# A change to a kernel

A Trainium2 kernel in Tile. Each change is traced through the code before it is run; then its result is given, and at the end why.

## The inputs

The reference program's inputs, by name, type and shape:

~~~text
x: float32 [2, 512, 64, 32]
L0_conv_Wq: float32 [576, 512]
L0_conv_Wk: float32 [576, 512]
L0_conv_Wv: float32 [512, 512]
L0_conv_Wout: float32 [512, 512]
L0_conv_bout: float32 [512]
L1_attn_Wqkv: float32 [512, 1536]
L1_attn_Wout: float32 [512, 512]
L1_attn_bout: float32 [512]
L1_attn_conv_w: float32 [8, 1, 33, 1]
L1_ffn_qidx: int32 [512, 512]
L1_ffn_scales: float32 [4096]
L1_ffn_W: float32 [512, 512]
~~~

## The kernel

This version passes the check below. Parts that the changes do not touch are left out, as marked.

~~~python
from contextlib import ExitStack
import numpy as np
import concourse.bass as bass
import concourse.tile as tile
from concourse import bass_isa, mybir
from concourse._compat import with_exitstack
from concourse.masks import make_identity
F32 = mybir.dt.float32
I32 = mybir.dt.int32
AF = mybir.ActivationFunctionType
ALU = mybir.AluOpType
AX = mybir.AxisListType
P = 128
B, C, H, W = 2, 512, 64, 32
S = H * W
KC = C // P
HEADS, D = 8, 64
NPAIR = HEADS // 2
TB = 512
NTB = S // TB
NST = S // P
LM, POOL = 256, S // 256
PINV_ITERS = 6
KER, HALO = 33, 16
BANDW = P + 2 * HALO + 2 * (P - HALO)
# ... lines 26 to 49 left out
    done=None,
):
    nc = tc.nc
    dram = ctx.enter_context(tc.tile_pool(name="dram", bufs=1, space=bass.MemoryType.DRAM))
    const = ctx.enter_context(tc.tile_pool(name="const", bufs=1))
    small = ctx.enter_context(tc.tile_pool(name="small", bufs=4))
    ps = ctx.enter_context(tc.tile_pool(name="ps", bufs=2, space=bass.MemoryType.PSUM))
    if done is None:
        x1_d = dram.tile([B, C, S], F32, name="x1_d")
        xh_d = dram.tile([B, C, S], F32, name="xh_d")
    else:
        x1_d, xh_d, pooled, pooled_ctx = done
    band_d = dram.tile([HEADS, P * (BANDW + 1)], F32, name="band_d")
    ident = const.tile([P, P], F32, name="ident")
    make_identity(nc, ident)
    mean_w = const.tile([P, P], F32, name="mean_w")
    nc.vector.memset(mean_w, 1.0 / C)
    eps = const.tile([P, 1], F32, name="eps")
    nc.vector.memset(eps, 1e-5)
    b0_sb = const.tile([P, KC], F32, name="b0_sb")
    nc.sync.dma_start(b0_sb, b0)
    b1_sb = const.tile([P, KC], F32, name="b1_sb")
    nc.sync.dma_start(b1_sb, b1)
    def chunked(ap):
        return ap.rearrange("(k p) n -> p k n", p=P)
    def sc_bank(name):
        return ps.tile([P, 512], F32, tag="sc", name=name, bufs=4)
    def pt_bank(name):
        return ps.tile([P, 512], F32, tag="pt", name=name, bufs=2)
    def ms_bank(name):
        return ps.tile([P, 512], F32, tag="ms", name=name, bufs=2)
    def evacuate(i, dst, src):
        if i % 2 == 0:
            nc.vector.tensor_copy(dst, src)
        else:
            nc.scalar.copy(dst, src)
    def weights_of(pool, q_ap, k_ap, n, name):
        p = pool.tile([P, n], F32, tag="p", name=f"p_{name}")
        nch = n // 512
        mx = small.tile([P, nch], F32, tag="mx", name=f"mx_{name}")
# ... lines 90 to 95 left out
        nm = small.tile([P, 1], F32, tag="nm", name=f"nm_{name}")
# ... lines 97 to 100 left out
    def values_of(pool, p, n, v_of, o_ap, name):
        nch = n // P
        pT = pool.tile([P, nch, P], F32, tag="pT", name=f"pT_{name}")
# ... lines 104 to 109 left out
        av = ms_bank(f"av_{name}")
        for c in range(nch):
            nc.tensor.matmul(av[:, : D + 1], lhsT=pT[:, c, :], rhs=v_of(c), start=c == 0, stop=c == nch - 1)
        rs = small.tile([P, 1], F32, tag="rs", name=f"rs_{name}")
        nc.vector.reciprocal(rs, av[:, D : D + 1])
        nc.vector.tensor_scalar(o_ap, av[:, :D], rs, None, ALU.mult)
    def into_columns(o, dst, name):
        ot = ms_bank(f"ot_{name}")
        nc.tensor.transpose(ot[:, :P], o, ident)
        nc.scalar.copy(dst, ot[:, :P])
    def layer_norm(pool, xb, name):
# ... lines 121 to 123 left out
        xn = pool.tile([P, KC, TB], F32, tag="xn", name=f"xn_{name}", bufs=2)
# ... lines 125 to 127 left out
        for k in range(KC):
            sq = pool.tile([P, TB], F32, tag="sq", name=f"sq_{name}_{k}", bufs=2)
            nc.scalar.activation(sq, xn[:, k, :], AF.Square)
            nc.tensor.matmul(var, lhsT=mean_w, rhs=sq, start=k == 0, stop=k == KC - 1)
        rstd = pool.tile([P, TB], F32, tag="rstd", name=f"rstd_{name}", bufs=2)
        nc.scalar.activation(rstd, var, AF.Sqrt, bias=eps, scale=1.0)
# ... lines 134 to 137 left out
    def project(w_of, r_of, nk, dst, scale, i, name):
        pp = sc_bank(f"pp_{name}")
        for k in range(nk):
            nc.tensor.matmul(pp, lhsT=w_of(k), rhs=r_of(k), start=k == 0, stop=k == nk - 1)
        if scale != 1.0:
            nc.scalar.mul(dst, pp, scale)
        else:
            evacuate(i, dst, pp)
    def project_values(pool, x_of, w_of, name):
        v = pool.tile([P, NST, 2, D + 1], F32, tag="v", name=f"v_{name}", bufs=1)
# ... lines 148 to 175 left out
    if done is None:
        pooled_ctx = ExitStack()
        pooled_pool = pooled_ctx.enter_context(tc.tile_pool(name="pooled", bufs=1, side="right"))
        pooled = [pooled_pool.tile([P, KC, LM], F32, name=f"pooled{b}") for b in range(B)]
        with ExitStack() as a_ctx:
            w0 = a_ctx.enter_context(tc.tile_pool(name="w0", bufs=1))
            xpool = a_ctx.enter_context(tc.tile_pool(name="xb0", bufs=5))
            qopool = a_ctx.enter_context(tc.tile_pool(name="qo0", bufs=NPAIR))
            kvpool = a_ctx.enter_context(tc.tile_pool(name="kv0", bufs=1))
            ppool = a_ctx.enter_context(tc.tile_pool(name="p0", bufs=2))
            lnpool = a_ctx.enter_context(tc.tile_pool(name="ln0", bufs=2))
            def load_x(b):
                tiles = []
                for t in range(NTB):
                    xb = xpool.tile([P, KC, TB], F32, tag="xb", name=f"x0_{b}_{t}")
                    nc.sync.dma_start(xb, chunked(x[b])[:, :, t * TB : (t + 1) * TB])
                    tiles.append(xb)
                return tiles
            wq_sb = w0.tile([P, KC + 1, C], F32, name="wq_sb")
            wk_sb = w0.tile([P, KC + 1, C], F32, name="wk_sb")
# ... lines 196 to 199 left out
            emb_sb = w0.tile([P, S], F32, name="emb_sb")
# ... lines 201 to 203 left out
            wv_sb = w0.tile([P, KC, C], F32, name="wv_sb")
            nc.sync.dma_start(wv_sb, chunked(wv0))
            wo0_sb = w0.tile([P, NPAIR, C], F32, name="wo0_sb")
            nc.sync.dma_start(wo0_sb, chunked(wo0))
            for b in range(B):
                if b:
                    xbs = load_x(b)
                qos = []
                for hp in range(NPAIR):
                    cols = slice(hp * P, (hp + 1) * P)
                    qo = qopool.tile([P, S], F32, tag="qo", name=f"qo0_{b}_{hp}")
                    kT = kvpool.tile([P, S], F32, tag="kT", name=f"kT0_{b}_{hp}")
                    qos.append(qo)
                    for t in range(NTB):
                        toks = slice(t * TB, (t + 1) * TB)
                        for w_sb, dst, scale, kind in ((wq_sb, qo, D**-0.5, "q"), (wk_sb, kT, 1.0, "k")):
                            project(
                                lambda k: w_sb[:, k, cols],
                                lambda k: xbs[t][:, k, :] if k < KC else emb_sb[:, toks],
                                KC + 1, dst[:, toks], scale, 0, f"{kind}0_{b}_{hp}_{t}",
                            )
                    v = project_values(
                        kvpool, lambda t: xbs[t], lambda k: wv_sb[:, k, cols], f"0_{b}_{hp}"
                    )
                    def second(i, p, o):
                        qt, h = divmod(i, 2)
                        name = f"0_{b}_{hp}_{qt}_{h}"
                        values_of(ppool, p, S, lambda c: v[:, c, h, :], o[:, h * D : (h + 1) * D], name)
                        if h == 1:
                            into_columns(o, qo[:, qt * P : (qt + 1) * P], name)
                    pending, o = None, None
                    for i in range(2 * NST):
                        qt, h = divmod(i, 2)
                        rows = slice(h * D, (h + 1) * D)
                        if h == 0:
                            o = small.tile([P, P], F32, tag="o", name=f"o0_{b}_{hp}_{qt}", bufs=3)
                        p = weights_of(
                            ppool, qo[rows, qt * P : (qt + 1) * P], kT[rows, :], S, f"0_{b}_{hp}_{qt}_{h}"
                        )
                        if pending is not None:
                            second(*pending)
                        pending = (i, p, o)
                    second(*pending)
                for t in range(NTB):
                    toks = slice(t * TB, (t + 1) * TB)
                    xb = xbs[t]
                    residual_projection(wo0_sb, b0_sb, qos, t, xb, f"0_{b}_{t}")
# ... lines 251 to 253 left out
                    nc.vector.tensor_reduce(
                        pooled[b][:, :, t * (TB // POOL) : (t + 1) * (TB // POOL)],
                        xn.rearrange("p k (m l) -> p k m l", l=POOL),
                        AX.X,
                        ALU.add,
                    )
    keep = ctx.enter_context(tc.tile_pool(name="keep", bufs=1))
    qL = [[keep.tile([P, LM], F32, name=f"qL{b}_{hp}") for hp in range(NPAIR)] for b in range(B)]
    kL = [[keep.tile([P, LM], F32, name=f"kL{b}_{hp}") for hp in range(NPAIR)] for b in range(B)]
    zT_all = keep.tile([P, B * HEADS, 2, LM], F32, name="zT_all")
    band = keep.tile([P, HEADS, BANDW], F32, name="band")
    mT = keep.tile([P, KC, C], F32, name="mT")
    def load_qkv(pool, hp, n, name):
        w = pool.tile([P, KC, n, P], F32, tag="wqkv", name=f"w1_{name}", bufs=2)
        for j in range(n):
            lo = j * HEADS * D + hp * P
            nc.sync.dma_start(w[:, :, j, :], chunked(wqkv[:, lo : lo + P]))
        return w
    with ExitStack() as b_ctx:
        with tc.tile_pool(name="bandrow", bufs=1) as brow:
            rows = brow.tile([P, HEADS, BANDW + 1], F32, name="rows")
            nc.vector.memset(rows, 0.0)
            nc.sync.dma_start(
                rows[:, :, P - HALO : P - HALO + KER], convr.partition_broadcast(P)
            )
            for h in range(HEADS):
                nc.sync.dma_start(band_d[h].rearrange("(p q) -> p q", q=BANDW + 1), rows[:, h, :])
            for h in range(HEADS):
                nc.sync.dma_start(
                    band[:, h, :], band_d[h][: P * BANDW].rearrange("(p q) -> p q", q=BANDW)
                )
        bp = b_ctx.enter_context(tc.tile_pool(name="b1", bufs=1))
        wff_sb = bp.tile([P, KC, C], F32, name="wff_sb")
        nc.sync.dma_start(wff_sb, chunked(wffT))
        sc_sb = bp.tile([P, KC, C // 64], F32, name="sc_sb")
        nc.sync.dma_start(sc_sb, scales)
        wl = bp.tile([P, KC, C], F32, name="wl")
        for k in range(KC):
            qi = bp.tile([P, C], I32, tag="qi", name=f"qi{k}", bufs=1)
            nc.sync.dma_start(qi, qidx[k * P : (k + 1) * P, :])
            qf = bp.tile([P, C], F32, tag="qf", name=f"qf{k}", bufs=2)
            nc.vector.tensor_copy(qf, qi)
            hit = bp.tile([P, C], F32, tag="hit", name=f"neg{k}", bufs=2)
            nc.vector.tensor_scalar(hit, qf, 0.0, float(len(NF4)), ALU.is_lt, ALU.mult)
            nc.vector.tensor_tensor(qf, qf, hit, ALU.add)
            nc.vector.tensor_scalar(qf, qf, 0.0, float(len(NF4) - 1), ALU.max, ALU.min)
            nc.vector.tensor_scalar(wl[:, k, :], qf, 0.0, NF4[0], ALU.is_equal, ALU.mult)
            for i, level in enumerate(NF4):
                if i and level:
                    hit = bp.tile([P, C], F32, tag="hit", name=f"hit{k}_{i}", bufs=2)
                    nc.vector.tensor_scalar(hit, qf, float(i), level, ALU.is_equal, ALU.mult)
                    nc.gpsimd.tensor_tensor(wl[:, k, :], wl[:, k, :], hit, ALU.add)
            for j in range(C // 64):
                blk = wl[:, k, j * 64 : (j + 1) * 64]
                nc.vector.tensor_scalar(blk, blk, sc_sb[:, k, j : j + 1], None, ALU.mult)
        eye = {}
        for val in (7.0, 13.0, 15.0):
            e = bp.tile([P, 2, LM], F32, name=f"eye{int(val)}")
            nc.vector.memset(e, 0.0)
            for k in range(2):
                nc.vector.tensor_scalar(e[:, k, k * P : (k + 1) * P], ident, val, None, ALU.mult)
            eye[val] = e
        X = [bp.tile([P, 2, LM], F32, name=f"X{i}") for i in range(B * HEADS)]
        rsum = bp.tile([P, B * HEADS, 2], F32, name="rsum")
        cmax = bp.tile([P, B * HEADS], F32, name="cmax")
        for hp in range(NPAIR):
            w = load_qkv(bp, hp, 2, f"b_{hp}")
            for b in range(B):
# ... lines 322 to 331 left out
                for h in range(2):
                    idx = b * HEADS + 2 * hp + h
                    rows_h = slice(h * D, (h + 1) * D)
                    sc = sc_bank(f"sc2_{idx}").rearrange("p (t n) -> p t n", n=LM)
                    for t in range(2):
                        nc.tensor.matmul(
                            sc[:, t, :],
                            lhsT=qL[b][hp][rows_h, t * P : (t + 1) * P],
                            rhs=kL[b][hp][rows_h, :],
                            start=True, stop=True,
                        )
                    nm = small.tile([P, 2], F32, tag="nm2", name=f"nm2_{idx}")
                    nc.vector.tensor_reduce(nm, sc, AX.X, ALU.max, negate=True)
                    for t in range(2):
                        nc.scalar.activation(
                            X[idx][:, t, :], sc[:, t, :], AF.Exp, bias=nm[:, t : t + 1], scale=1.0
                        )
                    rs = small.tile([P, 2], F32, tag="rs2", name=f"rs2_{idx}")
                    nc.vector.tensor_reduce(rs, X[idx], AX.X, ALU.add)
                    nc.vector.reciprocal(rs, rs)
                    for t in range(2):
                        nc.vector.tensor_scalar(
                            X[idx][:, t, :], X[idx][:, t, :], rs[:, t : t + 1], None, ALU.mult
                        )
                    nc.vector.tensor_reduce(rsum[:, idx, :], X[idx], AX.X, ALU.add)
                    cs = ms_bank(f"cs_{idx}")
                    for t in range(2):
# ... lines 359 to 362 left out
        rm = bp.tile([P, 1], F32, name="rm")
        nc.vector.tensor_reduce(rm, rsum.rearrange("p a b -> p (a b)"), AX.X, ALU.max)
        rall = bp.tile([P, 1], F32, name="rall")
        nc.gpsimd.partition_all_reduce(rall, rm, P, bass_isa.ReduceOp.max)
        zs = bp.tile([P, 1], F32, name="zs")
        nc.vector.tensor_reduce(zs, cmax, AX.X, ALU.max)
        nc.vector.tensor_scalar(zs, zs, float(C), rall, ALU.mult, ALU.mult)
        nc.vector.tensor_scalar(zs, zs, 1e-12, None, ALU.add)
        nc.vector.reciprocal(zs, zs)
        GRP = 4
        def product(lhsT, rhs, name):
            pr = sc_bank(f"pr_{name}").rearrange("p (t n) -> p t n", n=LM)
            for t in range(2):
                for k in range(2):
                    nc.tensor.matmul(
                        pr[:, t, :], lhsT=lhsT[:, k, t * P : (t + 1) * P], rhs=rhs[:, k, :],
                        start=k == 0, stop=k == 1,
                    )
            return pr
        def transposed(src, tag, name):
            tp = pt_bank(f"tp_{name}").rearrange("p (t n) -> p t n", n=LM)
            for r in range(2):
                for c in range(2):
                    nc.tensor.transpose(tp[:, c, r * P : (r + 1) * P], src[:, r, c * P : (c + 1) * P], ident)
            dst = bp.tile([P, 2, LM], F32, tag=tag, name=f"{tag}_{name}", bufs=GRP)
            nc.scalar.copy(dst, tp)
            return dst
        def minus(val, pr, tag, name):
            dst = bp.tile([P, 2, LM], F32, tag="m", name=f"{tag}_{name}", bufs=GRP + 2)
            nc.vector.scalar_tensor_tensor(dst, pr, -1.0, eye[val], ALU.mult, ALU.add)
            return dst
        for g in range(B * HEADS // GRP):
# ... lines 395 to 397 left out
            for n, i in enumerate(ids):
                z.append(bp.tile([P, 2, LM], F32, tag="z", name=f"z_{i}", bufs=GRP))
                nc.vector.tensor_scalar(z[n], xT[n], zs, None, ALU.mult)
                zT.append(bp.tile([P, 2, LM], F32, tag="zT", name=f"zT_{i}", bufs=GRP))
                nc.vector.tensor_scalar(zT[n], X[i], zs, None, ALU.mult)
            for it in range(PINV_ITERS):
                nm_ = [f"{i}_{it}" for i in ids]
                a, m = [], []
                for n in range(GRP):
                    pr = product(xT[n], z[n], f"a{nm_[n]}")
                    a.append(bp.tile([P, 2, LM], F32, tag="a", name=f"a_{nm_[n]}", bufs=GRP))
# ... lines 409 to 413 left out
                if it < PINV_ITERS - 1:
                    for n in range(GRP):
                        pr = product(zT[n], m[n], f"z{nm_[n]}")
                        z[n] = bp.tile([P, 2, LM], F32, tag="z", name=f"z_{nm_[n]}", bufs=GRP)
                        nc.vector.tensor_scalar(z[n], pr, 0.25, None, ALU.mult)
                    zT = [transposed(z[n], "zT", nm_[n]) for n in range(GRP)]
                else:
                    for n, i in enumerate(ids):
                        pr = product(m[n], zT[n], f"z{nm_[n]}")
                        nc.vector.tensor_scalar(zT_all[:, i], pr, 0.25, None, ALU.mult)
        for m in range(KC):
            mp = sc_bank(f"mp_{m}")
# ... lines 426 to 432 left out
    xhpool = ctx.enter_context(tc.tile_pool(name="xh", bufs=NTB))
    qopool = ctx.enter_context(tc.tile_pool(name="qo1", bufs=NPAIR))
    for b in range(B):
        xhs = []
        for t in range(NTB):
            xh = xhpool.tile([P, KC, TB], F32, tag="xh", name=f"xh_{b}_{t}")
            nc.sync.dma_start(xh, chunked(xh_d[b])[:, :, t * TB : (t + 1) * TB])
            xhs.append(xh)
        qos = []
        with ExitStack() as c_ctx:
            w1 = c_ctx.enter_context(tc.tile_pool(name=f"w1_{b}", bufs=2))
            kvpool = c_ctx.enter_context(tc.tile_pool(name=f"kv1_{b}", bufs=1))
            ppool = c_ctx.enter_context(tc.tile_pool(name=f"p1_{b}", bufs=2))
            for hp in range(NPAIR):
                w = load_qkv(w1, hp, 3, f"c_{b}_{hp}")
                qo = qopool.tile([P, S], F32, tag="qo", name=f"qo1_{b}_{hp}")
                kT = kvpool.tile([P, S], F32, tag="kT", name=f"kT1_{b}_{hp}")
                qos.append(qo)
                for j, (dst, scale, kind) in enumerate(((qo, D**-0.5, "q"), (kT, 1.0, "k"))):
                    for t in range(NTB):
                        project(
                            lambda k: w[:, k, j, :], lambda k: xhs[t][:, k, :], KC,
                            dst[:, t * TB : (t + 1) * TB], scale, 0, f"{kind}1_{b}_{hp}_{t}",
                        )
                v = project_values(kvpool, lambda t: xhs[t], lambda k: w[:, k, 2, :], f"1_{b}_{hp}")
                y = kvpool.tile([P, 2, 2, D], F32, tag="y", name=f"y_{b}_{hp}", bufs=2)
                def second3(i, p):
                    h, t = divmod(i, 2)
                    values_of(ppool, p, S, lambda c: v[:, c, h, :], y[:, h, t, :], f"3_{b}_{hp}_{i}")
                pending = None
                for i in range(4):
                    h, t = divmod(i, 2)
                    rows_h = slice(h * D, (h + 1) * D)
                    p = weights_of(
                        ppool, qL[b][hp][rows_h, t * P : (t + 1) * P], kT[rows_h, :], S, f"3_{b}_{hp}_{i}"
                    )
                    if pending is not None:
                        second3(*pending)
                    pending = (i, p)
                second3(*pending)
                u = kvpool.tile([P, 2, 2, D + 1], F32, tag="u", name=f"u_{b}_{hp}", bufs=2)
                nc.gpsimd.memset(u[:, :, :, D : D + 1], 1.0)
# ... lines 475 to 485 left out
                def first1(i):
                    p = ppool.tile([P, 2, 2, LM], F32, tag="p", name=f"p1_{b}_{hp}_{i}")
                    nm = small.tile([P, 2, 2], F32, tag="nm4", name=f"nm1_{b}_{hp}_{i}")
                    for h in range(2):
                        rows_h = slice(h * D, (h + 1) * D)
                        sc = sc_bank(f"sc1_{b}_{hp}_{i}_{h}").rearrange("p (t n) -> p t n", n=LM)
                        for t in range(2):
                            st = 2 * i + t
                            nc.tensor.matmul(
                                sc[:, t, :], lhsT=qo[rows_h, st * P : (st + 1) * P],
                                rhs=kL[b][hp][rows_h, :], start=True, stop=True,
                            )
                        nc.vector.tensor_reduce(nm[:, h, :], sc, AX.X, ALU.max, negate=True)
                        for t in range(2):
                            nc.scalar.activation(
# ... lines 501 to 503 left out
                def second1(i, p):
                    pT = ppool.tile([P, 2, 2, 2, P], F32, tag="pT", name=f"pT1_{b}_{hp}_{i}")
# ... lines 506 to 511 left out
                    for t in range(2):
                        st = 2 * i + t
                        name = f"1_{b}_{hp}_{st}"
                        acc = ms_bank(f"acc_{name}")
                        av = acc[:, : 2 * (D + 1)].rearrange("p (h d) -> p h d", h=2)
                        conv = acc[:, 256 : 256 + P]
                        near = [c for c in (st - 1, st, st + 1) if 0 <= c < NST]
                        for h in range(2):
                            for c in near:
# ... lines 521 to 527 left out
                        for h in range(2):
                            for c in range(2):
                                nc.tensor.matmul(
                                    av[:, h, :], lhsT=pT[:, h, t, c, :], rhs=u[:, h, c, :],
                                    start=c == 0, stop=c == 1,
                                )
                        o = small.tile([P, P], F32, tag="o", name=f"o_{name}", bufs=3)
                        nc.scalar.copy(o, conv)
                        rs = small.tile([P, 2, 1], F32, tag="rs3", name=f"rs_{name}")
                        nc.vector.reciprocal(rs, av[:, :, D : D + 1])
                        for h in range(2):
                            oh = o[:, h * D : (h + 1) * D]
                            nc.vector.scalar_tensor_tensor(
                                oh, av[:, h, :D], rs[:, h, :], oh, ALU.mult, ALU.add
                            )
                        into_columns(o, qo[:, st * P : (st + 1) * P], name)
                pending = None
                for i in range(NST // 2):
                    p = first1(i)
                    if pending is not None:
                        second1(*pending)
                    pending = (i, p)
                second1(*pending)
        with ExitStack() as d_ctx:
            w2 = d_ctx.enter_context(tc.tile_pool(name=f"w2_{b}", bufs=1))
            xpool = d_ctx.enter_context(tc.tile_pool(name=f"xb1_{b}", bufs=3))
            lnpool = d_ctx.enter_context(tc.tile_pool(name=f"ln1_{b}", bufs=2))
            wo1_sb = w2.tile([P, NPAIR, C], F32, name=f"wo1_sb{b}")
            nc.sync.dma_start(wo1_sb, chunked(wo1))
            for t in range(NTB):
                toks = slice(t * TB, (t + 1) * TB)
                xb = xpool.tile([P, KC, TB], F32, tag="xb", name=f"x1_{b}_{t}")
                nc.sync.dma_start(xb, chunked(x1_d[b])[:, :, toks])
                residual_projection(wo1_sb, b1_sb, qos, t, xb, f"1_{b}_{t}")
                xn = layer_norm(lnpool, xb, f"1_{b}_{t}")
                for m in range(KC):
                    fp = sc_bank(f"fp_{b}_{t}_{m}")
                    for k in range(KC):
                        nc.tensor.matmul(
                            fp, lhsT=mT[:, k, m * P : (m + 1) * P], rhs=xn[:, k, :],
                            start=k == 0, stop=k == KC - 1,
                        )
                    nc.vector.tensor_tensor(xb[:, m, :], fp, xb[:, m, :], ALU.add)
                nc.gpsimd.dma_start(chunked(out[b])[:, :, toks], xb)
SAFE = 60.0
@with_exitstack
def layer0(
    ctx: ExitStack,
    tc: tile.TileContext,
    x: bass.AP,
    freq: bass.AP,
    time: bass.AP,
    wq0: bass.AP,
    wk0: bass.AP,
    wv0: bass.AP,
# ... lines 583 to 588 left out
):
    nc = tc.nc
    const = ctx.enter_context(tc.tile_pool(name="const0", bufs=1))
    small = ctx.enter_context(tc.tile_pool(name="small0", bufs=2))
    ps = ctx.enter_context(tc.tile_pool(name="ps0", bufs=2, space=bass.MemoryType.PSUM))
    wpool = ctx.enter_context(tc.tile_pool(name="wf0", bufs=1))
    xpool = ctx.enter_context(tc.tile_pool(name="xf0", bufs=NTB))
    epool = ctx.enter_context(tc.tile_pool(name="ef0", bufs=1))
    qopool = ctx.enter_context(tc.tile_pool(name="qof0", bufs=NPAIR + 1))
    kvpool = ctx.enter_context(tc.tile_pool(name="kvf0", bufs=2))
    ppool = ctx.enter_context(tc.tile_pool(name="pf0", bufs=4))
    apool = ctx.enter_context(tc.tile_pool(name="af0", bufs=2))
    lpool = ctx.enter_context(tc.tile_pool(name="lf0", bufs=1))
    def chunked(ap):
        return ap.rearrange("(k p) n -> p k n", p=P)
    def bank(name):
        return ps.tile([P, 512], F32, tag="pp", name=name)
    mean_w = const.tile([P, P], F32, name="mean_wf")
    nc.vector.memset(mean_w, 1.0 / C)
    ones = const.tile([P, D], F32, name="ones_f")
    nc.vector.memset(ones, 1.0)
    halves = const.tile([P, P], F32, name="halves_f")
    nc.vector.memset(halves, 0.0)
    nc.vector.memset(halves[:D, :D], 1.0)
    nc.vector.memset(halves[D:, D:], 1.0)
    eps = const.tile([P, 1], F32, name="eps_f")
    nc.vector.memset(eps, 1e-5)
    b0_sb = const.tile([P, KC], F32, name="b0_f")
    nc.sync.dma_start(b0_sb, b0)
    bound = const.tile([P, B * NPAIR], F32, name="bound0")
    femb = const.tile([32, H], F32, name="femb")
    nc.sync.dma_start(femb, freq)
    temb = const.tile([32, W], F32, name="temb")
    nc.sync.dma_start(temb, time)
    w_sb, we = {}, {}
    for kind, w in (("q", wq0), ("k", wk0)):
        w_sb[kind] = wpool.tile([P, KC, C], F32, name=f"w{kind}_f")
        nc.sync.dma_start(w_sb[kind], chunked(w[:C, :]))
        we[kind] = wpool.tile([32, 2, C], F32, name=f"we{kind}_f")
        nc.sync.dma_start(we[kind], w[C:, :].rearrange("(s p) n -> p s n", p=32))
    def load_x(b):
        tiles = []
        for t in range(NTB):
            xb = xpool.tile([P, KC, TB], F32, tag="xb", name=f"xf_{b}_{t}")
            nc.sync.dma_start(xb, chunked(x[b])[:, :, t * TB : (t + 1) * TB])
            tiles.append(xb)
        return tiles
    xbs = load_x(0)
    wv_sb = wpool.tile([P, KC, C], F32, name="wv_f")
    nc.sync.dma_start(wv_sb, chunked(wv0))
    wo_sb = wpool.tile([P, NPAIR, C], F32, name="wo_f")
    nc.sync.dma_start(wo_sb, chunked(wo0))
    class Heads:
        def __init__(self, b, hp, xbs):
            self.b, self.hp, self.xbs = b, hp, xbs
            self.name = f"f0_{b}_{hp}"
        def units(self):
            cols = slice(self.hp * P, (self.hp + 1) * P)
            xbs = self.xbs
            self.q = qopool.tile([P, S], F32, tag="qo", name=f"q_{self.name}")
            self.k = kvpool.tile([P, S], F32, tag="k", name=f"k_{self.name}")
            self.v = kvpool.tile([P, NST, P], F32, tag="v", name=f"v_{self.name}")
            def embedded(kind):
                fp = bank(f"fp_{kind}_{self.name}")
                nc.tensor.matmul(fp[:, :H], lhsT=we[kind][:, 0, cols], rhs=femb, start=True, stop=True)
                nc.tensor.matmul(fp[:, H : H + W], lhsT=we[kind][:, 1, cols], rhs=temb, start=True, stop=True)
                ft = small.tile([P, H + W], F32, tag="ft", name=f"ft_{kind}_{self.name}")
                nc.vector.tensor_copy(ft, fp[:, : H + W])
                e = epool.tile([P, H, W], F32, tag="e", name=f"e_{kind}_{self.name}")
                nc.gpsimd.tensor_tensor(
                    e,
                    ft[:, :H].unsqueeze(2).to_broadcast([P, H, W]),
                    ft[:, H:].unsqueeze(1).to_broadcast([P, H, W]),
                    ALU.add,
                )
                return e.rearrange("p h w -> p (h w)")
            def project(kind, dst, e, t):
                toks = slice(t * TB, (t + 1) * TB)
                pp = bank(f"pp_{kind}_{self.name}_{t}")
                for k in range(KC):
                    nc.tensor.matmul(
                        pp, lhsT=w_sb[kind][:, k, cols], rhs=xbs[t][:, k, :], start=k == 0, stop=k == KC - 1
                    )
                nc.vector.tensor_tensor(dst[:, toks], pp, e[:, toks], ALU.add)
            def values(t):
                vp = bank(f"vp_{self.name}_{t}")
                for j in range(4):
                    for k in range(KC):
                        nc.tensor.matmul(
                            vp[:, j * P : (j + 1) * P],
                            lhsT=xbs[t][:, k, j * P : (j + 1) * P],
                            rhs=wv_sb[:, k, cols],
                            start=k == 0,
                            stop=k == KC - 1,
                        )
                nc.scalar.copy(self.v[:, 4 * t : 4 * t + 4, :], vp.rearrange("p (j d) -> p j d", d=P))
            for kind, dst in (("q", self.q), ("k", self.k)):
                e = embedded(kind)
                yield
                for t in range(NTB):
                    project(kind, dst, e, t)
                    yield
            for t in range(NTB):
                values(t)
                yield
            big = small.tile([P, 2], F32, tag="big", name=f"big_{self.name}")
            for i, m in enumerate((self.q, self.k)):
                nc.vector.tensor_reduce(big[:, i : i + 1], m, AX.X, ALU.max, apply_absolute_value=True)
            i = self.b * NPAIR + self.hp
            nc.vector.tensor_tensor(bound[:, i : i + 1], big[:, :1], big[:, 1:], ALU.mult)
            yield
        N_UNITS = 15
    def summed(a, name):
        s = ppool.tile([P, 2, TB], F32, tag="p", name=f"s_{name}")
        nc.gpsimd.tensor_tensor(s, a[:, :2, :], a[:, 2:, :], ALU.add)
        nc.gpsimd.tensor_tensor(s[:, 0, :], s[:, 0, :], s[:, 1, :], ALU.add)
        return s[:, 0, :]
    def finish_units(b, oTs):
        for t in range(NTB):
            toks = slice(t * TB, (t + 1) * TB)
            name = f"f0_{b}_{t}"
            xb = lpool.tile([P, KC, TB], F32, tag="xr", name=f"xr_{name}")
            nc.sync.dma_start(xb, chunked(x[b])[:, :, toks])
            for m in range(KC):
                yp = bank(f"yp_{name}_{m}")
                for k in range(NPAIR):
                    nc.tensor.matmul(
# ... lines 716 to 721 left out
                nc.vector.scalar_tensor_tensor(
                    xb[:, m, :], yp, b0_sb[:, m : m + 1], xb[:, m, :], ALU.add, ALU.add
                )
                yield
            nc.gpsimd.dma_start(chunked(x1_d[b])[:, :, toks], xb)
            total = summed(xb, f"x{name}")
            mean = bank(f"mean_{name}")
            nc.tensor.matmul(mean, lhsT=mean_w, rhs=total, start=True, stop=True)
            xn = lpool.tile([P, KC, TB], F32, tag="xn", name=f"xn_{name}")
            nc.vector.tensor_tensor(
                xn, xb, mean.unsqueeze(1).to_broadcast([P, KC, TB]), ALU.subtract
            )
            yield
            sq = ppool.tile([P, 2, TB], F32, tag="p", name=f"sq_{name}")
            sq2 = ppool.tile([P, 2, TB], F32, tag="p", name=f"sq2_{name}")
            nc.gpsimd.tensor_tensor(sq, xn[:, :2, :], xn[:, :2, :], ALU.mult)
            nc.gpsimd.tensor_tensor(sq2, xn[:, 2:, :], xn[:, 2:, :], ALU.mult)
            nc.gpsimd.tensor_tensor(sq, sq, sq2, ALU.add)
            var = bank(f"var_{name}")
            for j in range(2):
                nc.tensor.matmul(var, lhsT=mean_w, rhs=sq[:, j, :], start=j == 0, stop=j == 1)
            rstd = apool.tile([P, TB], F32, tag="rstd", name=f"rstd_{name}", bufs=1)
            nc.scalar.activation(rstd, var, AF.Sqrt, bias=eps, scale=1.0)
            nc.vector.reciprocal(rstd, rstd)
            nc.gpsimd.tensor_tensor(
                xn, xn, rstd.unsqueeze(1).to_broadcast([P, KC, TB]), ALU.mult
            )
            nc.gpsimd.dma_start(chunked(xh_d[b])[:, :, toks], xn)
            nc.vector.tensor_reduce(
                pooled[b][:, :, t * (TB // POOL) : (t + 1) * (TB // POOL)],
                xn.rearrange("p k (m l) -> p k m l", l=POOL),
                AX.X,
                ALU.add,
            )
            yield
    N_FINISH = NTB * (KC + 2)
    def attention(hd, filler, n_filler):
        steps = [(t, c) for t in range(NTB) for c in range(NST)]
        av, acc, done = None, None, 0
        def scores(t, c):
            sc = ps.tile([P, 2, TB], F32, tag="sc", name=f"sc_{hd.name}_{t}_{c}")
            for h in range(2):
                rows = slice(h * D, (h + 1) * D)
                nc.tensor.matmul(
                    sc[:, h, :],
                    lhsT=hd.k[rows, c * P : (c + 1) * P],
                    rhs=hd.q[rows, t * TB : (t + 1) * TB],
                    start=True,
                    stop=True,
                )
            p = ppool.tile([P, 2, TB], F32, tag="p", name=f"p_{hd.name}_{t}_{c}")
            nc.scalar.activation(p, sc, AF.Exp, scale=D**-0.5)
            return p
        pending = None
        first = None
        for i in range(len(steps) + 1):
            p = scores(*steps[i]) if i < len(steps) else None
            if pending is not None:
                (t, c), pp = pending
                if c == 0:
                    av = ps.tile([P, TB], F32, tag="av", name=f"av_{hd.name}_{t}")
                    acc = apool.tile([P, 2, TB], F32, tag="acc", name=f"acc_{hd.name}_{t}")
                for h in range(2):
                    half = slice(h * D, (h + 1) * D)
                    nc.tensor.matmul(
                        av[half, :], lhsT=hd.v[:, c, half], rhs=pp[:, h, :], start=c == 0, stop=c == NST - 1
                    )
                if c == 0:
                    first = pp
                else:
                    nc.vector.tensor_tensor(acc, first if c == 1 else acc, pp, ALU.add)
                if c == NST - 1:
                    rs = bank(f"rs_{hd.name}_{t}")
                    for h in range(2):
                        nc.tensor.matmul(
                            rs[h * D : (h + 1) * D, :], lhsT=ones, rhs=acc[:, h, :], start=True, stop=True
                        )
                    rinv = apool.tile([P, TB], F32, tag="rinv", name=f"rinv_{hd.name}_{t}", bufs=1)
                    nc.vector.reciprocal(rinv, rs)
                    nc.vector.tensor_tensor(hd.q[:, t * TB : (t + 1) * TB], av, rinv, ALU.mult)
            pending = (steps[i], p) if p is not None else None
            while done * len(steps) < n_filler * (i + 1) and next(filler, filler) is not filler:
                done += 1
        for _ in filler:
            pass
    def chain(*gens):
        for g in gens:
            yield from g
    todo = [(b, hp) for b in range(B) for hp in range(NPAIR)]
    cur = Heads(0, 0, xbs)
    for _ in cur.units():
# ... lines 813 to 815 left out
    for n, (b, hp) in enumerate(todo):
        nxt, fillers, n_fill = None, [], 0
        if n + 1 < len(todo):
            nb, nhp = todo[n + 1]
            if nb != b:
                xbs = load_x(nb)
            nxt = Heads(nb, nhp, xbs)
        if finish is not None:
            fillers.append(finish)
            n_fill += N_FINISH
            finish = None
        if nxt is not None:
            fillers.append(nxt.units())
            n_fill += Heads.N_UNITS
# ... lines 830 to 835 left out
    for _ in finish:
        pass
    bp = bank("bp_f0")
    nc.tensor.matmul(bp[:, : B * NPAIR], lhsT=halves, rhs=bound, start=True, stop=True)
    ok = small.tile([P, B * NPAIR], F32, name="ok_f0")
    nc.vector.tensor_scalar(ok, bp[:, : B * NPAIR], D**-0.5, SAFE, ALU.mult, ALU.is_lt)
    oks = small.tile([P, 1], F32, name="oks_f0")
    nc.vector.tensor_reduce(oks, ok, AX.X, ALU.min)
    nc.vector.tensor_scalar(oks, oks, -1.0, 1.0, ALU.mult, ALU.add)
    nc.gpsimd.partition_all_reduce(bad, oks, P, bass_isa.ReduceOp.max)
@with_exitstack
def conv_attn_hybrid(
    ctx: ExitStack,
    tc: tile.TileContext,
    x: bass.AP,
    emb: bass.AP,
    freq: bass.AP,
    time: bass.AP,
    wq0: bass.AP,
    wk0: bass.AP,
# ... lines 856 to 859 left out
):
    nc = tc.nc
    dram = ctx.enter_context(tc.tile_pool(name="dram_f", bufs=1, space=bass.MemoryType.DRAM))
    keep = ctx.enter_context(tc.tile_pool(name="keep_f", bufs=1))
    x1_d = dram.tile([B, C, S], F32, name="x1_fd")
    xh_d = dram.tile([B, C, S], F32, name="xh_fd")
    bad = keep.tile([P, 1], F32, name="bad")
    bad_i = keep.tile([P, 1], I32, name="bad_i")
    pooled_ctx = ExitStack()
    pooled_pool = pooled_ctx.enter_context(tc.tile_pool(name="pooled_f", bufs=1, side="right"))
    pooled = [pooled_pool.tile([P, KC, LM], F32, name=f"pooled_f{b}") for b in range(B)]
    layer0(tc, x, freq, time, wq0, wk0, wv0, wo0, b0, x1_d, xh_d, pooled, bad)
    nc.vector.tensor_copy(bad_i, bad)
    general = (x, emb, wq0, wk0, wv0, wo0, b0) + rest
    general_path(tc, *general, done=(x1_d, xh_d, pooled, pooled_ctx))
    again = nc.values_load(bad_i[:1, :1])
    with tc.If(again > 0):
        general_path(tc, *general)
def _embedding():
# ... lines 879 to 883 left out
    ln_x = ln_x.reshape(H, nf).T * np.arange(1, nf + 1, dtype=f)[:, None]
    freq = np.stack([np.cos(ln_x), np.sin(ln_x)], axis=1).reshape(2 * nf, H)
    nt = 16
    k = np.arange(0, nt, dtype=f) + f(0.5)
    xs = np.arange(0, nt * W, dtype=f).reshape(W, nt).T
    theta = k[:, None] * xs / f(W * nt) * f(6.283185307179586)
    time = np.stack([np.cos(theta), np.sin(theta)], axis=1).reshape(2 * nt, W)
    return np.concatenate([np.repeat(freq, W, axis=1), np.tile(time, (1, H))], axis=0).astype(f)
def _layout(i):
    per_partition = lambda a: a.reshape(KC, P, -1).transpose(1, 0, 2)
    emb = _embedding()
    return {
        "x": i["x"].reshape(B, C, S),
        "emb": emb,
        "freq": emb[:32, ::W],
        "time": emb[32:, :W],
        "wq0": i["L0_conv_Wq"],
        "wk0": i["L0_conv_Wk"],
# ... lines 902 to 912 left out
def kernel(**inputs):
# ... lines 914 to 917 left out
    for name, a in _layout({k: np.asarray(v) for k, v in inputs.items()}).items():
        a = np.ascontiguousarray(a)
        arrays[f"in_{name}_dram"] = a
        args.append(
            nc.dram_tensor(f"in_{name}_dram", a.shape, mybir.dt.from_np(a.dtype), kind="ExternalInput").ap()
        )
    args.append(nc.dram_tensor("out_0_dram", (B, C, S), F32, kind="ExternalOutput").ap())
# ... lines 925 to 929 left out
~~~

## The check

Each version is built for the chip and then run in the instruction-level simulator with its race detector on. The run must end, and the outputs must be finite and agree with the reference within bounds. A version can fail by a data race, a semaphore race, a deadlock, NaN or inf, wrong values, a read of memory that it has not written, or a refusal by the build. The simulator fills memory that was never written with NaN and refuses most reads of bytes that still belong to an earlier tile. Tile gives a tile its slot at its first write; tiles of one tag take their slots in the order in which the code first writes them, while other ready work may be reordered; a deadlock over slots is found when the kernel is built.

## Change 1, to the kernel above

~~~diff
--- before.py
+++ after.py
@@ -570,6 +570,7 @@
                     nc.vector.tensor_tensor(xb[:, m, :], fp, xb[:, m, :], ALU.add)
                 nc.gpsimd.dma_start(chunked(out[b])[:, :, toks], xb)
 SAFE = 60.0
+GROUP = 2
 @with_exitstack
 def layer0(
     ctx: ExitStack,
@@ -596,7 +597,7 @@
     epool = ctx.enter_context(tc.tile_pool(name="ef0", bufs=1))
     qopool = ctx.enter_context(tc.tile_pool(name="qof0", bufs=NPAIR + 1))
     kvpool = ctx.enter_context(tc.tile_pool(name="kvf0", bufs=2))
-    ppool = ctx.enter_context(tc.tile_pool(name="pf0", bufs=4))
+    ppool = ctx.enter_context(tc.tile_pool(name="pf0", bufs=5))
     apool = ctx.enter_context(tc.tile_pool(name="af0", bufs=2))
     lpool = ctx.enter_context(tc.tile_pool(name="lf0", bufs=1))
     def chunked(ap):
@@ -616,16 +617,16 @@
     b0_sb = const.tile([P, KC], F32, name="b0_f")
     nc.sync.dma_start(b0_sb, b0)
     bound = const.tile([P, B * NPAIR], F32, name="bound0")
-    femb = const.tile([32, H], F32, name="femb")
-    nc.sync.dma_start(femb, freq)
-    temb = const.tile([32, W], F32, name="temb")
-    nc.sync.dma_start(temb, time)
+    emb_sb = const.tile([64, H + W], F32, name="emb_f")
+    nc.vector.memset(emb_sb, 0.0)
+    nc.sync.dma_start(emb_sb[:32, :H], freq)
+    nc.sync.dma_start(emb_sb[32:, H:], time)
     w_sb, we = {}, {}
     for kind, w in (("q", wq0), ("k", wk0)):
         w_sb[kind] = wpool.tile([P, KC, C], F32, name=f"w{kind}_f")
         nc.sync.dma_start(w_sb[kind], chunked(w[:C, :]))
-        we[kind] = wpool.tile([32, 2, C], F32, name=f"we{kind}_f")
-        nc.sync.dma_start(we[kind], w[C:, :].rearrange("(s p) n -> p s n", p=32))
+        we[kind] = wpool.tile([64, C], F32, name=f"we{kind}_f")
+        nc.sync.dma_start(we[kind], w[C:, :])
     def load_x(b):
         tiles = []
         for t in range(NTB):
@@ -650,8 +651,7 @@
             self.v = kvpool.tile([P, NST, P], F32, tag="v", name=f"v_{self.name}")
             def embedded(kind):
                 fp = bank(f"fp_{kind}_{self.name}")
-                nc.tensor.matmul(fp[:, :H], lhsT=we[kind][:, 0, cols], rhs=femb, start=True, stop=True)
-                nc.tensor.matmul(fp[:, H : H + W], lhsT=we[kind][:, 1, cols], rhs=temb, start=True, stop=True)
+                nc.tensor.matmul(fp[:, : H + W], lhsT=we[kind][:, cols], rhs=emb_sb, start=True, stop=True)
                 ft = small.tile([P, H + W], F32, tag="ft", name=f"ft_{kind}_{self.name}")
                 nc.vector.tensor_copy(ft, fp[:, : H + W])
                 e = epool.tile([P, H, W], F32, tag="e", name=f"e_{kind}_{self.name}")
@@ -740,7 +740,7 @@
             var = bank(f"var_{name}")
             for j in range(2):
                 nc.tensor.matmul(var, lhsT=mean_w, rhs=sq[:, j, :], start=j == 0, stop=j == 1)
-            rstd = apool.tile([P, TB], F32, tag="rstd", name=f"rstd_{name}", bufs=1)
+            rstd = apool.tile([P, TB], F32, tag="rinv", name=f"rstd_{name}", bufs=1)
             nc.scalar.activation(rstd, var, AF.Sqrt, bias=eps, scale=1.0)
             nc.vector.reciprocal(rstd, rstd)
             nc.gpsimd.tensor_tensor(
@@ -772,35 +772,39 @@
             p = ppool.tile([P, 2, TB], F32, tag="p", name=f"p_{hd.name}_{t}_{c}")
             nc.scalar.activation(p, sc, AF.Exp, scale=D**-0.5)
             return p
-        pending = None
+        def values(step, pp):
+            nonlocal av, acc, first
+            t, c = step
+            if c == 0:
+                av = ps.tile([P, TB], F32, tag="av", name=f"av_{hd.name}_{t}")
+                acc = apool.tile([P, 2, TB], F32, tag="acc", name=f"acc_{hd.name}_{t}")
+            for h in range(2):
+                half = slice(h * D, (h + 1) * D)
+                nc.tensor.matmul(
+                    av[half, :], lhsT=hd.v[:, c, half], rhs=pp[:, h, :], start=c == 0, stop=c == NST - 1
+                )
+            if c == 0:
+                first = pp
+            else:
+                nc.vector.tensor_tensor(acc, first if c == 1 else acc, pp, ALU.add)
+            if c == NST - 1:
+                rs = bank(f"rs_{hd.name}_{t}")
+                for h in range(2):
+                    nc.tensor.matmul(
+                        rs[h * D : (h + 1) * D, :], lhsT=ones, rhs=acc[:, h, :], start=True, stop=True
+                    )
+                rinv = apool.tile([P, TB], F32, tag="rinv", name=f"rinv_{hd.name}_{t}", bufs=1)
+                nc.vector.reciprocal(rinv, rs)
+                nc.vector.tensor_tensor(hd.q[:, t * TB : (t + 1) * TB], av, rinv, ALU.mult)
         first = None
-        for i in range(len(steps) + 1):
-            p = scores(*steps[i]) if i < len(steps) else None
-            if pending is not None:
-                (t, c), pp = pending
-                if c == 0:
-                    av = ps.tile([P, TB], F32, tag="av", name=f"av_{hd.name}_{t}")
-                    acc = apool.tile([P, 2, TB], F32, tag="acc", name=f"acc_{hd.name}_{t}")
-                for h in range(2):
-                    half = slice(h * D, (h + 1) * D)
-                    nc.tensor.matmul(
-                        av[half, :], lhsT=hd.v[:, c, half], rhs=pp[:, h, :], start=c == 0, stop=c == NST - 1
-                    )
-                if c == 0:
-                    first = pp
-                else:
-                    nc.vector.tensor_tensor(acc, first if c == 1 else acc, pp, ALU.add)
-                if c == NST - 1:
-                    rs = bank(f"rs_{hd.name}_{t}")
-                    for h in range(2):
-                        nc.tensor.matmul(
-                            rs[h * D : (h + 1) * D, :], lhsT=ones, rhs=acc[:, h, :], start=True, stop=True
-                        )
-                    rinv = apool.tile([P, TB], F32, tag="rinv", name=f"rinv_{hd.name}_{t}", bufs=1)
-                    nc.vector.reciprocal(rinv, rs)
-                    nc.vector.tensor_tensor(hd.q[:, t * TB : (t + 1) * TB], av, rinv, ALU.mult)
-            pending = (steps[i], p) if p is not None else None
-            while done * len(steps) < n_filler * (i + 1) and next(filler, filler) is not filler:
+        pending = []
+        for i in range(0, len(steps) + 1, GROUP):
+            group = steps[i : i + GROUP]
+            made = [(step, scores(*step)) for step in group]
+            for step, pp in pending:
+                values(step, pp)
+            pending = made
+            while done * len(steps) < n_filler * (i + GROUP) and next(filler, filler) is not filler:
                 done += 1
         for _ in filler:
             pass
~~~

### Trace

1. Hunks, in order.
- `GROUP = 2`: a constant.
- `pf0` bufs 4 to 5: tag `p` in SBUF, tiles [128, 2, 512] fp32, 4096 B per partition each.
- `femb`, `temb` replaced by `emb_sb` [64, 96]: one memset, two DMAs; `we[kind]` goes from [32, 2, 512] to [64, 512].
- `embedded`: two K=32 matmuls become one K=64 matmul into `fp[:, :96]`, tag `pp`.
- `rstd` moves from tag `rstd` to tag `rinv` in `af0`, bufs=1.
- `attention`: the second half becomes `values`; scores are issued two steps at a time; tags `sc`, `av`, `pp`, `p`, `acc`, `rinv`; filler pacing.

2. Who writes `emb_sb` before its first read? `nc.vector.memset(emb_sb, 0.0)` covers 64 x 96. `emb_sb[:32, :H]` takes `freq` [32, 64]; `emb_sb[32:, H:]` is partitions 32 to 63, columns 64 to 95, and takes `time`, which is `emb[32:, :W]`, [32, 32] by the `reshape(2 * nt, W)` with nt = 16. Both DMAs overlap the memset on one tile, and Tile tracks write-after-write on a tile, so they follow it. The off-diagonal blocks keep their zeros. Each DMA takes its partitions from dim 0 only.

3. Does the merged matmul give the same numbers? The old view `"(s p) n -> p s n", p=32` into [32, 2, C] shows that `w[C:, :]` has 64 rows: rows 0 to 31 met `femb`, rows 32 to 63 met `temb`. Now `we[kind][:, cols]` is [64, 128] and `emb_sb` is [64, 96]. Output column j < 64 sums rows 0 to 31 against `freq` and rows 32 to 63 against zero; column j >= 64 sums rows 0 to 31 against zero and rows 32 to 63 against `time`. Both operands are fp32 in SBUF and start at partition 0; the output is 96 fp32 columns in one bank with `start=True`. The copy `fp[:, : H + W]` reads exactly what was written.

4. SBUF space. Tag `p` gains 4096 B. Tag `rstd` disappears: 2048 B freed. Each `we` row shrinks from 2 x 512 x 4 = 4096 B to 2048 B: 4096 B freed over two kinds. `femb` (256 B) and `temb` (128 B) give way to 384 B. The net is 2048 B less per partition. PSUM tags are untouched: `pp` 2 banks, `sc` 2 x 2 banks, `av` 2 banks, 8 in all.

5. Can `rstd` and `rinv` share one slot? Both are [128, 512] fp32, bufs=1. `rinv` is written by `reciprocal(rinv, rs)` and last read on the next line. `rstd` is written by the Sqrt activation and last read by the GpSimd `xn, xn, rstd` multiply, before the unit's `yield`. So in code order each tile's life ends before the next tile of the tag is first written. `rstd` waits for an earlier `rinv` multiply, which needs earlier `av`, `rs` and the earlier score reads of that block of `hd.q`; `rinv` waits for an earlier GpSimd multiply, which needs earlier `xn`, `var`. Every wait points backward in code order, so no cycle forms. The bytes are fully rewritten by each owner before a read.

6. The loop by hand. `len(steps)` = 4 x 16 = 64; `range(0, 65, 2)` gives i = 0, 2, ..., 64.
- i = 0: scores (0,0), (0,1); `pending` empty.
- i = 2: scores (0,2), (0,3); values (0,0) allocates `av`, `acc`, sets `first`; values (0,1) runs `acc = first + pp`, the first write of `acc`.
- i = 16: scores (1,0), (1,1); values (0,14), (0,15), which closes t = 0.
- i = 18: values (1,0) opens a new `av`, `acc`.
- i = 64: `steps[64:66]` is empty, `made = []`; values (3,14), (3,15) run.
All 64 steps reach `values` once, in order. `nonlocal av, acc, first` is legal because `first = None` binds the name in `attention`, and that line runs before the first call.

7. The in-place write to `hd.q`. Values (t,15) writes `hd.q[:, t*512:(t+1)*512]`. All scores of t were issued by the previous trip; the scores of the same trip read block t+1. At i = 16 the write goes to columns 0 to 511 while scores read 512 to 1023. No score reads an overwritten block.

8. Do five `p` slots suffice? At trip i the two `pending` tiles are live and `made` adds two: four. `first` (c = 0) is last read at c = 1, in the same group since NST = 16 is even, so it adds nothing. After `values`, only the two `made` tiles are live when fillers run. A finish unit takes `s` from `summed` (last read by the `mean` matmul, before its `yield`), or `sq` and `sq2` together (last read by the `var` matmuls and the GpSimd add, before their `yield`). The peak in code order is 2 + 2 = 4, one under five. A tile that waits for a slot waits on readers that stand earlier in the code.

9. Two `sc` slots with two scores in a row? Trip i writes both slots; each is released by its Exp, which needs a `p` slot, available by step 8. Trip i+2's first score matmul waits on trip i's first Exp, earlier in code. The two heads use row groups 0 to 63 and 64 to 127; the Trainium skill, "PSUM — Partial Sum Buffer", warns that different row tiles must not write one bank at once. `sc[:, h, :]` is 512 fp32, a whole 2 KiB bank per h, and the two live `sc` tiles hold separate banks.

10. Accumulation in `av`. The same page states that a first matmul clears bits only for its bank and the quadrants it writes. `av[half, :]` for h = 0 covers quadrants 0 and 1, for h = 1 quadrants 2 and 3, both with K = 128 rows. No score or filler matmul targets the `av` bank, so the reordering leaves both groups intact. `av` and `acc` each have two slots; t+2 reuses the slot released at (t,15).

11. Filler pacing. The bound becomes `done * 64 < n_filler * (i + 2)`; at i = 62 it allows all `n_filler` units, and `for _ in filler` drains any rest. `pp` banks in filler units: `mean` is read by the subtract before its `yield`; the `yp` lines are partly left out. The unit order inside `filler` is unchanged, so tag order for `qo`, `k`, `v`, `e` stays. The call to `attention` is left out.

12. Forecast. No step found a fault. The riskiest new access is the DMA pair into the freshly zeroed `emb_sb`, closed by the memset line preceding them on the same tile; next is the shared `rinv` slot, closed by `rstd`'s last read standing before the `yield`; then the `p` count of four against five slots. The version should pass.

Verdict before the run: it passes the check (chance of passing: 88 in 100).

### Result

The version passed the check. It also gave the right result on a Trainium2 chip.

## Why change 1 passed

A near version failed with a data race:

~~~text
PsumBankConflict: PSUM bank conflict (core 0): PE WRITE(fp_q_f0_0_0_141) and the earlier PE WRITE(fp_q_f0_0_0_141) both use PSUM bank 0, partitions 0-31, and nothing orders them: the earlier instruction is PE instruction #1 and engine PE is only synchronized with PE instructions through #0. PSUM collision: two Tensor Engine matmuls from different row tiles (stationary operands at SBUF partitions 0 and 32, tiling mode 32x128) write the same PSUM bank quadrant (partitions 0-127 and 0-127) without ordering. The PE array runs different row tiles of one tiling mode concurrently; on trn2 this is NRT error 1004 (PSUM_COLLISION) at 4 or more fp32 columns per matmul and silently wrong sums at 1-2 col [cut]
~~~

From that version to this one:

~~~diff
--- before.py
+++ after.py
@@ -618,7 +618,8 @@
     nc.sync.dma_start(b0_sb, b0)
     bound = const.tile([P, B * NPAIR], F32, name="bound0")
-    emb_sb = const.tile([64, H], F32, name="emb_f")
-    nc.sync.dma_start(emb_sb[:32, :], freq)
-    nc.sync.dma_start(emb_sb[32:, :W], time)
+    emb_sb = const.tile([64, H + W], F32, name="emb_f")
+    nc.vector.memset(emb_sb, 0.0)
+    nc.sync.dma_start(emb_sb[:32, :H], freq)
+    nc.sync.dma_start(emb_sb[32:, H:], time)
     w_sb, we = {}, {}
     for kind, w in (("q", wq0), ("k", wk0)):
@@ -651,6 +652,5 @@
             def embedded(kind):
                 fp = bank(f"fp_{kind}_{self.name}")
-                nc.tensor.matmul(fp[:, :H], lhsT=we[kind][:32, cols], rhs=emb_sb[:32, :], start=True, stop=True)
-                nc.tensor.matmul(fp[:, H : H + W], lhsT=we[kind][32:, cols], rhs=emb_sb[32:, :W], start=True, stop=True)
+                nc.tensor.matmul(fp[:, : H + W], lhsT=we[kind][:, cols], rhs=emb_sb, start=True, stop=True)
                 ft = small.tile([P, H + W], F32, tag="ft", name=f"ft_{kind}_{self.name}")
                 nc.vector.tensor_copy(ft, fp[:, : H + W])
~~~

The weakest place was `embedded`. Once `we[kind]` became `[64, C]`, the time rows sat at SBUF partition 32. The near version kept two matmuls, on `we[kind][:32, cols]` and `we[kind][32:, cols]`, into `fp[:, :H]` and `fp[:, H : H + W]`. The message names both writes to `fp_q_f0_0_0_141`, with stationary operands "at SBUF partitions 0 and 32": two row tiles in one bank, nothing ordering them.

The rule comes from the message and from the Trainium skill, "PSUM — Partial Sum Buffer", which agree: different row tiles of one tiling mode may not write one bank × quadrant at once, even at disjoint columns. At 64 and 32 columns this would likely be error 1004 on a chip; not run.

The first kernel also wrote `fp` twice, but `we[kind][:, 0, cols]` and `we[kind][:, 1, cols]` both start at partition 0, one row tile.

The passing version has a single writer: `nc.tensor.matmul(fp[:, : H + W], lhsT=we[kind][:, cols], rhs=emb_sb, start=True, stop=True)`. It is exact because `nc.vector.memset(emb_sb, 0.0)` zeroes the off-diagonal blocks, so columns 0 to 63 sum rows 0 to 31 and columns 64 to 95 sum rows 32 to 63. The chip run confirms the values.

The trace in hindsight. Steps 2 and 3 decided it: one K=64 matmul over the zeroed block-diagonal `emb_sb` gives the same 96 columns. The trace applied the row-tile rule only to `sc` in step 9; it did not say that the merge is what keeps `fp` free of that conflict once the time rows sit at partition 32. Step 11 rested on left-out lines (the `yp` matmuls, the call to `attention`), and step 2 took the shape of `time` from the partly left-out `_embedding`. The build and the run settle the doubts over slots: the shared `rinv` slot, and four live `p` tiles in five slots.

To carry over. When a change moves a matmul's stationary operand to a new start partition (0 to 32 here), list every matmul that writes the same PSUM bank × quadrant and check that none come from different row tiles of one tiling mode without ordering. When two such matmuls are merged over a block-diagonal operand, check which line zeroes the off-diagonal blocks before the first read.
